# A change to a kernel

A Trainium2 kernel in raw Bass. Each change is traced through the code before it is run; then its result is given, and at the end why.

## The inputs

From the reference program:

~~~python
kernel_name = 'mk_gps_d2_gnn_r32_4f9cf1'
~~~

The reference program's inputs, by name, type and shape:

~~~text
x: float32 [3125, 256]
src: int32 [50000]
dst: int32 [50000]
edge_type_2: int32 [50000]
L0_gnn_W: float32 [3, 2, 256, 256]
L0_gnn_bias: float32 [3, 256]
L0_gnn_loop_w: float32 [3, 256, 256]
L0_gnn_ln_gamma: float32 [3, 256]
L0_gnn_ln_beta: float32 [3, 256]
L0_mix_kln_weight: float32 [8, 1, 32]
L0_mix_kln_bias: float32 [8, 1, 32]
L0_mix_vln_weight: float32 [8, 1, 32]
L0_mix_vln_bias: float32 [8, 1, 32]
L0_ffn_W_fx: float32 [256, 512]
L0_ffn_b_fx: float32 [512]
L0_ffn_W_x: float32 [256, 512]
L0_ffn_b_x: float32 [512]
L0_ffn_W_slice: float32 [64, 64]
L0_ffn_b_slice: float32 [64]
L0_ffn_W_q: float32 [64, 64]
L0_ffn_W_k: float32 [64, 64]
L0_ffn_W_v: float32 [64, 64]
L0_ffn_W_out: float32 [512, 256]
L0_ffn_b_out: float32 [256]
L0_ffn_temperature: float32 [1, 8, 1, 1]
L1_gnn_weight: float32 [256, 256]
L1_gnn_attn_l: float32 [4, 64]
L1_gnn_attn_r: float32 [4, 64]
L1_mix_w_norm1: float32 [256]
L1_mix_w_qkv: float32 [256, 768]
L1_mix_w_out: float32 [256, 256]
L1_mix_b_out: float32 [256]
L1_mix_w_norm2: float32 [256]
L1_ffn_gamma: float32 [256]
L1_ffn_beta: float32 [256]
L1_ffn_Wr: float32 [256, 8]
L1_ffn_br: float32 [8]
L1_ffn_W1: float32 [8, 256, 512]
L1_ffn_b1: float32 [8, 512]
L1_ffn_W2: float32 [8, 512, 256]
L1_ffn_b2: float32 [8, 256]
~~~

## The kernel

This version passes the check below. Parts that the changes do not touch are left out, as marked.

~~~python
from contextlib import ExitStack
import concourse.bass as bass
from concourse import mybir
ALU = mybir.AluOpType
ACT = mybir.ActivationFunctionType
AX = mybir.AxisListType
F32 = mybir.dt.float32
F16 = mybir.dt.float16
I32 = mybir.dt.int32
U32 = mybir.dt.uint32
N = 3125
D = 256
E = 50000
WIN = 25
P = N // WIN
RELS = 2
LAYERS = 3
EC = E // P
SLOT = 128
TILES = (E + WIN * (SLOT - 1)) // SLOT
RING = 16
HALF = RING // 2
TILES += -TILES % RING
HEADS = 8
HC = D // HEADS
SD = 64
INNER = HEADS * SD
GH, GD = 4, 64
EXPERTS, HID = 8, 512
# ... lines 30 to 33 left out
class Order:
    def __init__(self, engine, semaphore, tile=0, per=0):
        self.engine, self.semaphore, self.start, self.per, self.k = engine, semaphore, tile * per, per, 0
    def then(self, instruction):
        instruction.then_inc(self.semaphore, 1)
        self.k += 1
        self.engine.wait_ge(self.semaphore, self.start + self.k)
    def close(self):
        assert self.k == self.per, (self.k, self.per)
def wait_from(engine, semaphore, value):
# ... lines 44 to 63 stand in the diff
    def __init__(self, nc, A, out, keep):
        self.nc, self.A, self.out, self.keep = nc, A, out, keep
        self.X = self.sb(keep, "X", [P, WIN, D])
        self.ident = self.sb(keep, "ident", [128, 128])
        self.tri = self.sb(keep, "tri", [128, 128])
        self.ones = self.sb(keep, "ones", [128, 128])
        self.iota = self.sb(keep, "iota", [128, TILES], F16)
# ... lines 71 to 73 left out
        self.rstd = self.sb(keep, "rstd", [P, WIN])
        self.nmr = self.sb(keep, "nmr", [P, WIN])
        self.stats = self.sb(keep, "stats", [P, WIN, 6])
        self.fin = self.sb(keep, "fin", [P, 4, WIN])
        self.banks = [keep.enter_context(nc.psum_tensor(f"bank{i}", [128, 512], F32)) for i in range(8)]
        self.sems = []
    def sb(self, scope, name, shape, dt=F32):
        return scope.enter_context(self.nc.sbuf_tensor(name, shape, dt))
    def sem(self, *names):
        got = [self.nc.alloc_semaphore(name=n) for n in names]
        self.sems += got
        return got[0] if len(got) == 1 else got
# ... lines 86 to 89 left out
    def normalised(self, out, t):
        return self.nc.vector.tensor_scalar(out, self.X[:, t, :], col(self.rstd, t), col(self.nmr, t), ALU.mult, ALU.add)
    def finish_stats(self, order, var_ready, std_ready, base=0):
        v, fin = self.nc.vector, self.fin
        m0, s0, m1, s1 = (self.stats[:, :, i] for i in (1, 2, 4, 5))
        mean2, d, s, var = (fin[:, i, :] for i in range(4))
# ... lines 96 to 100 left out
        order.then(v.scalar_tensor_tensor(out=var, in0=s, scalar=1.0 / D, in1=d, op0=ALU.mult, op1=ALU.add))
# ... lines 102 to 109 left out
def row_bcast(vector, rows):
    return vector.unsqueeze(0).to_broadcast([rows, vector.shape[0]])
def load_stage(c):
    nc, A = c.nc, c.A
    x_landed, landed, order_s, var_ready, std_ready = c.sem("x_landed", "consts_landed", "load_order", "load_var", "load_std")
    with nc.Block() as block:
        @block.gpsimd
        def _(pool):
            pool.dma_start(c.X[:, :, :], A["x"].rearrange("(p t) d -> p t d", t=WIN)).then_inc(x_landed, 16)
        @block.sync
        def _(sp):
            pairs = [(c.ident, "c_ident"), (c.tri, "c_tri"), (c.iota, "c_iota"), (c.iota_f, "c_iota_f"),
                     (c.blocks, "c_blocks"), (c.heads, "c_heads")]
            for buffer, name in pairs:
                sp.dma_start(buffer[:, :], A[name]).then_inc(landed, 16)
            sp.wait_ge(landed, 16 * len(pairs))
# ... lines 126 to 136 left out
        def _(act):
            c.root(act, var_ready, std_ready)
def mix0_stage(c, mixer):
    nc, A = c.nc, c.A
    with ExitStack() as scope:
        def sb(*a):
            return c.sb(scope, *a)
# ... lines 144 to 150 left out
        landed, order_s, xc_ready, sq_ready, ss_ready, std_ready, z_ready, z_used, zeroed, g_ready = c.sem(
            *("mx_" + n for n in ("landed", "order", "xc_ready", "sq_ready", "ss_ready", "std_ready", "z_ready", "z_used", "zeroed", "g_ready")))
# ... lines 153 to 156 left out
            def _(sp):
                with nc.allow_non_contiguous_dma(reason="512 floats, once"):
                    for i, n in enumerate(("L0_mix_kln_weight", "L0_mix_kln_bias")):
                        sp.dma_start(kcol[:, :, i], A[n].rearrange("(a h) o e -> (h o e) a", a=2)).then_inc(landed, 16)
                for i, n in enumerate(("L0_mix_vln_weight", "L0_mix_vln_bias")):
                    sp.dma_start(vrow[:, i, :], row_bcast(A[n].rearrange("h o e -> (h o e)"), 128)).then_inc(landed, 16)
# ... lines 163 to 183 left out
                def step(t, b):
                    wait_from(dve, z_used, t - 1)
                    for k in range(2):
                        last = v.tensor_tensor(z[:, b, k, 0:128].rearrange("p (h e) -> p h e", e=HC),
                                               xc[:, t, k * 128:(k + 1) * 128].rearrange("p (h e) -> p h e", e=HC),
                                               rz[:, bass.ds(t * HEADS + 4 * k, 4)].unsqueeze(2).to_broadcast([P, 4, HC]), ALU.mult)
                        last.then_inc(z_ready, 1)
# ... lines 191 to 206 left out
            def _(act):
                act.wait_ge(xc_ready, 1)
                nc.scalar.activation(sq[:, :, :], xc[:, :, :], ACT.Square).then_inc(sq_ready, 1)
                act.wait_ge(ss_ready, 1)
                nc.scalar.activation(rz[:, :], rz[:, :], ACT.Sqrt).then_inc(std_ready, 1)
# ... lines 212 to 214 left out
                def step(t, b):
                    pe.wait_ge(z_ready, 2 * t + 2)
                    for k in range(2):
                        zk = z[:, b, k, :]
                        nc.tensor.matmul(c.banks[0][:, 129 * k:129 * k + 129], zk[:, 0:128], zk, start=False, stop=False, skip_group_check=True)
                        last = nc.tensor.matmul(c.banks[1][:, 128 * k:128 * k + 128], c.ones[0:P, :], zk[:, 0:128], start=False, stop=False, skip_group_check=True)
                    last.then_inc(z_used, 1)
# ... lines 222 to 224 left out
def sort_stage(c, slot_row, slot_dst, slot_win):
    nc, A = c.nc, c.A
    with ExitStack() as scope:
        def sb(name, shape, dt=F32):
            return c.sb(scope, "so_" + name, shape, dt)
        masks = sb("masks", [P, WIN, EC], F16)
        raw = sb("raw", [P, 3, EC], I32)
        win, row, rank, code_hi, code_lo, tmp, tile_of, row_of, zero = (
            sb(n, [P, EC])[:, :] for n in ("win", "row", "rank", "code_hi", "code_lo", "tmp", "tile_of", "row_of", "zero"))
        scans = sb("scans", [P, 2, EC])
        counts, ntile, base = sb("counts", [P, WIN]), sb("ntile", [P, WIN]), sb("base", [P, WIN])
        cum, own = sb("cum", [P, WIN + 1]), sb("own", [1, TILES])
        landed, order_s, counted, summed = c.sem("so_landed", "so_order", "so_counted", "so_summed")
        with nc.Block() as block:
            @block.sync
            def _(sp):
                for i, n in enumerate(("dst", "src", "edge_type_2")):
                    sp.dma_start(raw[:, i, :], A[n].rearrange("(p j) -> p j", j=EC)).then_inc(landed, 16)
            @block.vector
            def _(dve):
# ... lines 245 to 282 left out
                for w in range(WIN - 1):
                    order.then(v.scalar_tensor_tensor(out=own[:, :], in0=c.iota[0:1, :], scalar=cum[0:1, w + 1:w + 2], in1=own[:, :], op0=ALU.is_ge, op1=ALU.add))
                order.then(v.tensor_copy(slot_win[:, :], own[:, :]))
            @block.tensor
            def _(pe):
                pe.wait_ge(counted, WIN)
# ... lines 289 to 314 stand in the diff
                order.then(v.tensor_copy(lo, c.banks[1][:, 0:TILES]))
                order.then(v.tensor_scalar(mid, lo, 1.0 / 128, -63.5 / 128, ALU.mult, ALU.add))
                order.then(v.tensor_scalar(mid, mid, ROUND, ROUND, ALU.add, ALU.subtract))
                order.then(v.scalar_tensor_tensor(out=lo, in0=mid, scalar=-128.0, in1=lo, op0=ALU.mult, op1=ALU.add))
# ... lines 319 to 335 stand in the diff
    n_ = lambda name: f"me{layer}_{name}"
    with ExitStack() as scope:
# ... lines 338 to 350 stand in the diff
            def _(sp):
                for r in range(RELS):
# ... lines 353 to 359 stand in the diff
                    sp.wait_ge(y_ready, t + 1)
                    sp.dma_start(ty[:, :, t, :], y[:, b, :].rearrange("p (r d) -> p r d", r=RELS)).then_inc(y_stored[b], 16)
                over_tiles(sp, step)
                sp.wait_ge(y_stored[0], 16 * (WIN // 2 + 1))
                sp.wait_ge(y_stored[1], 16 * (WIN // 2))
            @block.vector
# ... lines 366 to 399 stand in the diff
                    c.root(act, var_ready, std_ready)
                def copy_t(t, b):
                    if not first:
                        act.wait_ge(n_ready, t + 1)
                        nc.scalar.activation(h[:, b, :], h[:, b, :], ACT.Relu).then_inc(h_ready, 1)
                    act.wait_ge(turned, t + 1)
                    wait_from(act, products, t - 1)
                    nc.scalar.activation(hT[:, b, :, :], c.banks[b][:, 0:256].rearrange("p (k n) -> p k n", k=2)[:, :, 0:P], ACT.Copy).then_inc(t_ready, 1)
                def copy_y(t, b):
                    act.wait_ge(products, t + 1)
# ... lines 410 to 416 stand in the diff
                    pe.wait_ge(h_ready, t + 1)
                    wait_from(pe, t_ready, t - 1)
                    for k in range(2):
                        last = nc.tensor.transpose(c.banks[b][:, k * 128:k * 128 + P], h[:, b, k * 128:(k + 1) * 128], c.ident[0:P, 0:P])
                    last.then_inc(turned, 1)
                def multiply(t, b):
                    pe.wait_ge(t_ready, t + 1)
                    wait_from(pe, y_ready, t - 1)
                    wait_from(pe, kept, t - 1)
                    for k in range(2):
# ... lines 427 to 442 stand in the diff
    with ExitStack() as scope:
        def sb(name, shape, dt=F32):
            return c.sb(scope, n_(name), shape, dt)
        index = sb("index", [128, 2, HALF], I32)
        got, hot = sb("got", [128, RING, D]), sb("hot", [128, 4, P])
        index_ready, released, summed, hot_ready, added, zeroed = c.sem(
            *(n_(n) for n in ("index_ready", "released", "summed", "hot_ready", "added", "zeroed")))
        gathered = [c.sem(n_(f"gathered{g}")) for g in range(RING)]
        with nc.Block() as block:
# ... lines 452 to 460 stand in the diff
                                                     bass.IndirectOffsetOnAxis(ap=index[:, k, g:g + 1], axis=0)).then_inc(gathered[k * HALF + g], 16)
                half(0, 0)
                half(HALF, 1)
# ... lines 464 to 469 stand in the diff
                    pe.wait_ge(hot_ready, s + g + 1)
                    wait_from(pe, added, s + g - 3)
                    pe.wait_ge(gathered[g], s + 16)
                    nc.tensor.matmul(c.banks[g % 4][0:P, 0:D], hot[:, g % 4, :], got[:, g, :], start=True, stop=True).then_inc(summed, 1)
                for g in range(RING):
# ... lines 475 to 484 left out
                def add(s, g):
                    w = dve.value_load(slot_win[0:1, bass.ds(s + g, 1)], min_val=0, max_val=WIN - 1)
                    dve.wait_ge(summed, s + g + 1)
                    wait_from(dve, added, s + g)
                    v.tensor_tensor(aggr[:, bass.ds(w, 1), :].rearrange("p o d -> p (o d)"), aggr[:, bass.ds(w, 1), :].rearrange("p o d -> p (o d)"),
                                    c.banks[g % 4][0:P, 0:D], ALU.add).then_inc(added, 1)
# ... lines 491 to 504 left out
    nc, A = c.nc, c.A
    with ExitStack() as scope:
        gamma, normed = c.sb(scope, "go_gamma", [P, D]), c.sb(scope, "go_normed", [P, 2, D])
        landed, order_s, var_ready, std_ready, x_order, var2_ready, std2_ready, added = c.sem(
            *("go_" + n for n in ("landed", "order", "var", "std", "x_order", "var2", "std2", "added")))
        with nc.Block() as block:
            @block.sync
            def _(sp):
                sp.dma_start(gamma[:, :], row_bcast(A["L0_gnn_ln_gamma"][LAYERS - 1], P)).then_inc(landed, 16)
# ... lines 514 to 537 left out
            def _(act):
                c.root(act, var_ready, std_ready)
                c.root(act, var2_ready, std2_ready)
STATS_STEPS = 8
def slice_stage(c):
    nc, A, banks = c.nc, c.A, c.banks
    with ExitStack() as scope:
        def sb(name, shape, dt=F32):
            return c.sb(scope, "sl_" + name, shape, dt)
# ... lines 547 to 587 left out
                def _(act):
                    for k in range(2):
                        act.wait_ge(turned, 4 * k + 4)
                        nc.scalar.activation(w_xT[:, :, k * 128:k * 128 + 128], banks[k][:, :].rearrange("p (a n) -> p a n", a=4), ACT.Copy).then_inc(copied, 1)
# ... lines 592 to 607 left out
        with ExitStack() as s1:
            def qb(name, shape, dt=F32):
                return c.sb(s1, "sla_" + name, shape, dt)
            h, hT = qb("h", [P, 2, D]), qb("hT", [128, 2, 2, P])
            e, w = qb("e", [P, 2, INNER]), qb("w", [P, 2, INNER])
            peak, total = qb("peak", [P, 2, HEADS]), qb("total", [P, 2, HEADS])
            order_s, h_ready, turned, t_ready, logits, e_ready, exped, r_ready, w_ready, w_kept, pooled = c.sem(
                *("sla_" + n for n in ("order", "h_ready", "turned", "t_ready", "logits", "e_ready", "exped", "r_ready", "w_ready", "w_kept", "pooled")))
            by_head = "p (h g) -> p h g"
            with nc.Block() as block:
                @block.vector
                def _(dve):
# ... lines 620 to 622 left out
                    def make_h(t, b):
                        wait_from(dve, pooled, t - 1)
                        c.normalised(h[:, b, :], t).then_inc(h_ready, 1)
                    def softmax(t, b):
# ... lines 627 to 629 left out
                        order.then(v.tensor_reduce(peak[:, b, :], p, AX.X, ALU.max))
                        wait_from(dve, w_ready, t - 1)
                        v.tensor_tensor(eb, p, peak[:, b, :].unsqueeze(2).to_broadcast([P, HEADS, SD]), ALU.subtract).then_inc(e_ready, 1)
# ... lines 633 to 639 stand in the diff
                        pool.wait_ge(r_ready, t + 1)
                        wait_from(pool, pooled, t - 1)
                        wait_from(pool, w_kept, t - 1)
                        nc.gpsimd.tensor_tensor(w[:, b, :].rearrange(by_head, h=HEADS), e[:, b, :].rearrange(by_head, h=HEADS),
                                                total[:, b, :].unsqueeze(2).to_broadcast([P, HEADS, SD]), ALU.mult).then_inc(w_ready, 1)
                    over_tiles(pool, weights)
                @block.scalar
                def _(act):
                    def copy_t(t, b):
                        act.wait_ge(turned, t + 1)
                        wait_from(act, logits, t - 1)
                        nc.scalar.activation(hT[:, b, :, :], banks[b][:, 0:256].rearrange("p (k n) -> p k n", k=2)[:, :, 0:P], ACT.Copy).then_inc(t_ready, 1)
                    def exp(t, b):
                        act.wait_ge(e_ready, t + 1)
# ... lines 654 to 660 stand in the diff
                        pe.wait_ge(h_ready, t + 1)
                        wait_from(pe, t_ready, t - 1)
# ... lines 663 to 670 left out
                    def pool_x(t, b):
                        pe.wait_ge(w_ready, t + 1)
                        for a in range(4):
                            wa = w[:, b, a * 128:(a + 1) * 128]
# ... lines 675 to 681 stand in the diff
            w_fx, b_fx = rb("w_fx", [128, 2, INNER]), rb("b_fx", [1, INNER])
# ... lines 683 to 692 left out
                def _(sp):
                    sp.dma_start(w_fx[:, :, :], A["L0_ffn_W_fx"].rearrange("(k p) n -> p k n", k=2)).then_inc(landed, 16)
                    sp.dma_start(b_fx[:, :], A["L0_ffn_b_fx"].unsqueeze(0)).then_inc(landed, 16)
                    for i, n in enumerate("qkv"):
                        sp.dma_start(w_qkv[:, i, :], A[f"L0_ffn_W_{n}"]).then_inc(landed, 16)
                    sp.dma_start(w_out[:, :, :], A["L0_ffn_W_out"].rearrange("(h c) n -> c h n", c=SD)).then_inc(landed, 16)
# ... lines 699 to 780 left out
        with ExitStack() as s3:
            w, wT = c.sb(s3, "slc_w", [P, 2, INNER]), c.sb(s3, "slc_wT", [128, 2, 4, P])
            order_s, w_ready, turned, t_ready, products, added, var_ready, std_ready = c.sem(
                *("slc_" + n for n in ("order", "w_ready", "turned", "t_ready", "products", "added", "var", "std")))
            with nc.Block() as block:
                @block.gpsimd
                def _(pool):
                    def stage(t, b):
                        wait_from(pool, turned, t - 1)
                        nc.gpsimd.tensor_copy(w[:, b, :], W[:, t, :]).then_inc(w_ready, 1)
                    over_tiles(pool, stage)
                @block.tensor
                def _(pe):
                    def turn(t, b):
# ... lines 795 to 799 left out
                    def multiply(t, b):
                        pe.wait_ge(t_ready, t + 1)
                        wait_from(pe, added, t - 1)
                        o = banks[2 + b][0:P, 0:D]
# ... lines 804 to 810 stand in the diff
                        act.wait_ge(turned, t + 1)
                        wait_from(act, products, t - 1)
                        nc.scalar.activation(wT[:, b, :, :], banks[b][:, :].rearrange("p (a n) -> p a n", a=4)[:, :, 0:P], ACT.Copy).then_inc(t_ready, 1)
                    over_tiles(act, copy_t)
# ... lines 815 to 817 left out
                    def add(t, b):
                        dve.wait_ge(products, t + 1)
                        nc.vector.tensor_tensor(c.X[:, t, :], c.X[:, t, :], banks[2 + b][0:P, 0:D], ALU.add).then_inc(added, 1)
                        dve.wait_ge(added, t + 1)
                        nc.vector.bn_stats(c.stats[:, t, :], c.X[:, t, :]).then_inc(order_s, 1)
# ... lines 823 to 827 left out
def attention_stage(c):
    nc, A, banks = c.nc, c.A, c.banks
    KV = 128 + 4
    with ExitStack() as scope:
        def sb(name, shape, dt=F32):
            return c.sb(scope, "at_" + name, shape, dt)
# ... lines 834 to 837 left out
        XTW = GD * GH + GH
# ... lines 839 to 844 left out
        with ExitStack() as s1:
# ... lines 846 to 859 left out
            with nc.Block() as block:
# ... lines 861 to 872 left out
                    def step(t, b):
                        sp.wait_ge(xt_ready, t + 1)
                        sp.dma_start(tx[:, t, :], xt[:, b, 0:XTW]).then_inc(stored[b], 16)
                        sp.dma_start(tl[:, t, :], xt[:, b, XTW:XTW + GH]).then_inc(stored[b], 16)
# ... lines 877 to 880 left out
                def _(dve):
# ... lines 882 to 897 left out
                    def make_h(t, b):
                        wait_from(dve, turned, t - 1)
                        c.normalised(h[:, b, :], t).then_inc(h_ready, 1)
                    def elu(t, b):
                        dve.wait_ge(products, t + 1)
                        wait_from(dve, kq_ready, 2 * t - 2)
                        r = col(rms, t)
# ... lines 905 to 911 stand in the diff
                        pool.wait_ge(exped, t + 1)
                        nc.gpsimd.tensor_tensor(Q[:, t, :], e[:, b, 0:D], m[:, b, 0:D], ALU.add).then_inc(kq_ready, 1)
                        wait_from(pool, summed, t - 1)
# ... lines 915 to 917 left out
                def _(act):
                    act.wait_ge(ms_ready, 1)
                    nc.scalar.activation(rms[:, :], rms[:, :], ACT.Sqrt).then_inc(rms_std, 1)
                    def copy_t(t, b):
# ... lines 922 to 924 left out
                    def spread(t, b):
                        act.wait_ge(products, t + 1)
                        wait_from(act, summed, t - 1)
                        nc.scalar.activation(v_[:, b, :, 0:128], banks[b][0:P, D:2 * D].rearrange("p (a n) -> p a n", a=2), ACT.Identity, scale=col(rms, t)).then_inc(v_ready, 1)
                        if not isinstance(t, int) or t >= 2:
                            act.wait_ge(stored[b], t * 16 - 16 * b)
# ... lines 931 to 937 stand in the diff
                    def head(t, b):
                        pe.wait_ge(h_ready, t + 1)
# ... lines 940 to 953 left out
                    def sums(t, b):
                        pe.wait_ge(kq_ready, 2 * t + 2)
                        pe.wait_ge(v_ready, t + 1)
                        for a in range(2):
# ... lines 958 to 964 stand in the diff
                return c.sb(s2, "atb_" + name, shape, dt)
            q, qT, z = rb("q", [P, 2, D]), rb("qT", [128, 2, 2, P]), rb("z", [P, 2, 2, 4])
            att, aT = rb("att", [P, 2, D]), rb("aT", [128, 2, 2, P])
            (kv_ready, q_ready, turned, t_ready, products, att_ready, turned2, t2_ready, products2, order_s, h_order, added, got_x, got_l) = c.sem(
                *("atb_" + n for n in ("kv_ready", "q_ready", "turned", "t_ready", "products", "att_ready", "turned2", "t2_ready", "products2",
                                       "order", "h_order", "added", "got_x", "got_l")))
            with nc.Block() as block:
                @block.gpsimd
                def _(pool):
                    def stage(t, b):
                        wait_from(pool, turned, t - 1)
                        nc.gpsimd.tensor_copy(q[:, b, :], Q[:, t, :]).then_inc(q_ready, 1)
# ... lines 977 to 983 left out
                def _(pe):
                    mm = nc.tensor.matmul
                    def turn(t, b):
# ... lines 987 to 996 left out
                    def out(t, b):
# ... lines 998 to 1005 left out
                        for k in range(2):
# ... lines 1007 to 1013 stand in the diff
                        act.wait_ge(turned, t + 1)
                        wait_from(act, products, t - 1)
                        nc.scalar.activation(qT[:, b, :, :], banks[b][:, 0:256].rearrange("p (k n) -> p k n", k=2)[:, :, 0:P], ACT.Copy).then_inc(t_ready, 1)
                    def copy_a(t, b):
# ... lines 1018 to 1024 stand in the diff
                    for a in range(2):
# ... lines 1026 to 1029 left out
                    def divide(t, b):
# ... lines 1031 to 1040 left out
                    def add(t, b):
                        order = Order(dve, h_order, t, 1)
                        order.then(c.normalised(H[:, t, :], t))
                        dve.wait_ge(products2, t + 1)
# ... lines 1045 to 1051 stand in the diff
            score, peak, msg, part = ub("score", [P, WIN, GH]), ub("peak", [P, WIN]), ub("msg", [P, WIN, GD]), ub("part", [P, WIN, GD])
            rs, w_n2, g = ub("rs", [P, WIN]), ub("w_n2", [P, D]), ub("g", [P, 2, D])
            scaled = ub("scaled", [P, 2, D])
            landed, order_s, s_ready, exped, ms_ready, rooted, scaled_ready, g_ready, g_used, x_order, added, var_ready, std_ready, rs_ready = c.sem(
# ... lines 1056 to 1058 left out
                def _(sp):
                    sp.dma_start(w_n2[:, :], row_bcast(A["L1_mix_w_norm2"], P)).then_inc(landed, 16)
# ... lines 1061 to 1099 left out
                def _(pool):
                    def scale(t, b):
                        pool.wait_ge(scaled_ready, t + 1)
                        wait_from(pool, added, t - 1)
                        nc.gpsimd.tensor_tensor(g[:, b, :], scaled[:, b, :], w_n2[:, :], ALU.mult).then_inc(g_ready, 1)
                    pool.wait_ge(landed, 16)
                    over_tiles(pool, scale)
# ... lines 1107 to 1112 left out
                    def scale(t, b):
                        wait_from(act, g_ready, t - 1)
                        nc.scalar.activation(scaled[:, b, :], H[:, t, :], ACT.Copy, scale=col(rs, t)).then_inc(scaled_ready, 1)
# ... lines 1116 to 1118 left out
def router(c, scope, XN, WF):
    nc, A, banks = c.nc, c.A, c.banks
    with ExitStack() as s1:
        def sb(name, shape, dt=F32):
            return c.sb(s1, "ro_" + name, shape, dt)
# ... lines 1124 to 1126 left out
        logit, top, index = sb("logit", [P, 2, EXPERTS]), sb("top", [P, 2, 8]), sb("index", [P, 2, 8], U32)
        tops, picks = sb("tops", [P, WIN, 2]), sb("picks", [P, WIN, 2])
        w1, w2, part = sb("w1", [P, WIN]), sb("w2", [P, WIN]), sb("part", [P, WIN, EXPERTS])
        (landed, order_s, h_ready, turned, t_ready, kept, logits, late_s, gap_ready, exped, passed) = c.sem(
            *("ro_" + n for n in ("landed", "order", "h_ready", "turned", "t_ready", "kept", "logits", "late", "gap", "exped", "passed")))
        with nc.Block() as block:
            @block.sync
            def _(sp):
                with nc.allow_non_contiguous_dma(reason="512 floats, once"):
                    for i, n in enumerate(("L1_ffn_gamma", "L1_ffn_beta")):
                        sp.dma_start(affine[:, i, :], A[n].rearrange("(k p) -> p k", p=128)).then_inc(landed, 16)
                sp.dma_start(w_r[:, :, :], A["L1_ffn_Wr"].rearrange("(k p) n -> p k n", k=2)).then_inc(landed, 16)
                sp.dma_start(b_r[:, :], A["L1_ffn_br"].unsqueeze(0)).then_inc(landed, 16)
            @block.vector
            def _(dve):
                v = nc.vector
                def make_h(t, b):
                    wait_from(dve, turned, t - 1)
                    c.normalised(h[:, b, :], t).then_inc(h_ready, 1)
                def best(t, b):
# ... lines 1147 to 1151 left out
                    dve.sem_inc(passed, 1)
# ... lines 1153 to 1159 stand in the diff
                order.then(v.tensor_scalar(w1[:, :], w2[:, :], 1.0, None, ALU.add))
# ... lines 1161 to 1169 left out
            def _(pool):
                def keep(t, b):
                    pool.wait_ge(t_ready, 2 * t + 2)
                    nc.gpsimd.tensor_copy(XN[:, :, bass.ds(t * P, P)], xT[:, b, :, :]).then_inc(kept, 1)
                over_tiles(pool, keep)
            @block.scalar
            def _(act):
                def copy_t(t, b):
# ... lines 1178 to 1180 left out
                    for k in range(2):
                        nc.scalar.activation(xT[:, b, k, :], banks[b][:, k * 128:k * 128 + P], ACT.Identity,
                                             bias=affine[:, 1, k:k + 1], scale=affine[:, 0, k:k + 1]).then_inc(t_ready, 1)
# ... lines 1184 to 1188 left out
            def _(pe):
                def turn(t, b):
# ... lines 1191 to 1195 left out
                def route(t, b):
                    pe.wait_ge(t_ready, 2 * t + 2)
                    wait_from(pe, order_s, 5 * t - 9)
                    o = banks[2 + b][0:P, 0:EXPERTS]
                    for k in range(2):
# ... lines 1201 to 1207 stand in the diff
    with ExitStack() as scope:
        def sb(name, shape, dt=F32):
            return c.sb(scope, "ex_" + name, shape, dt)
# ... lines 1211 to 1216 left out
        landed, up, hid_ready, down, added, stored = c.sem(*("ex_" + n for n in ("landed", "up", "hid_ready", "down", "added", "stored")))
# ... lines 1218 to 1298 left out
            slot_row = c.sb(graph, "slot_row", [128, TILES], I32)
# ... lines 1300 to 1302 left out
            aggr, selfp = c.sb(graph, "aggr", [P, WIN, D]), c.sb(graph, "selfp", [P, WIN, D])
# ... lines 1304 to 1314 left out
    head = np.arange(128) // HC
# ... lines 1316 to 1336 left out
~~~

## The check

Each version is built for the chip and then run in the instruction-level simulator with its race detector on. The run must end, and the outputs must be finite and agree with the reference within bounds. A version can fail by a data race, a semaphore race, a deadlock, NaN or inf, wrong values, a read of memory that it has not written, or a refusal by the build. The simulator fills memory that was never written with NaN and refuses most reads of bytes that still belong to an earlier tile.

## Change 1, to the kernel above

~~~diff
--- before.py
+++ after.py
@@ -44,20 +44,21 @@
     if isinstance(value, int) and value <= 0:
         return
     engine.wait_ge(semaphore, value)
-def over_tiles(engine, step, ahead=None, count=WIN):
-    def both(t, b):
-        if ahead and not (isinstance(t, int) and t == count - 1):
-            ahead(t + 1, 1 - b)
-        step(t, b)
-    if ahead:
-        ahead(0, 0)
-    both(0, 0)
-    both(1, 1)
-    with engine.Fori(2, count - 1 - count % 2, 2) as i:
-        both(i, 0)
-        both(i + 1, 1)
-    if count % 2:
-        both(count - 1, 0)
+def over_tiles(engine, *steps, count=WIN):
+    steps = [s if isinstance(s, tuple) else (s, 0) for s in steps]
+    most = max(lead for _, lead in steps)
+    def round_(t, b, python):
+        for step, lead in steps:
+            if not python or 0 <= t + lead < count:
+                step(t + lead, (b + lead) % 2)
+    for t in range(-most, 2):
+        round_(t, t % 2, True)
+    pairs = (count - most - 2) // 2
+    with engine.Fori(2, 2 + 2 * pairs - 1, 2) as i:
+        round_(i, 0, False)
+        round_(i + 1, 1, False)
+    for t in range(2 + 2 * pairs, count):
+        round_(t, t % 2, True)
 def col(ap, t):
     return ap[:, bass.ds(t, 1)]
 class Chip:
@@ -289,26 +290,33 @@
                 nc.tensor.matmul(c.banks[0][0:P, 0:WIN], c.ones[0:P, 0:P], counts[:, :], start=True, stop=True)
                 nc.tensor.matmul(c.banks[1][0:P, 0:WIN], c.tri[0:P, 0:P], counts[:, :], start=True, stop=True).then_inc(summed, 1)
         G = 4
-        hot_hi, hot_lo = sb("hot_hi", [P, G, SLOT], F16), sb("hot_lo", [P, G, SLOT], F16)
-        hot_tile = sb("hot_tile", [P, G, TILES], F16)
+        rows16, hi16, lo16 = (sb(n, [P, EC], F16) for n in ("rows16", "hi16", "lo16"))
+        hot_row, hot_hi, hot_lo = (sb(n, [P, 2, G, SLOT], F16) for n in ("hot_row", "hot_hi", "hot_lo"))
+        hot_tile = sb("hot_tile", [P, 2, G, TILES], F16)
         hi, lo, mid = (sb(n, [128, TILES])[:, :] for n in ("hi", "lo", "mid"))
-        hots_ready, hots_used, zeroed, moved, move_order = c.sem("hots_ready", "hots_used", "mv_zeroed", "mv_moved", "mv_order")
+        cast_s, rows_ready, tiles_ready, hi_ready, lo_ready, hots_used, zeroed, moved, move_order = c.sem(
+            *("mv_" + n for n in ("cast", "rows_ready", "tiles_ready", "hi_ready", "lo_ready", "hots_used", "zeroed", "moved", "order")))
+        QUADS = EC // G
+        wide = [P, G, SLOT]
         with nc.Block() as block:
             @block.vector
             def _(dve):
                 v = nc.vector
                 v.memset(c.banks[0][:, :], 0.0).then_inc(zeroed, 1)
                 v.memset(c.banks[1][:, :], 0.0).then_inc(zeroed, 1)
-                def hots(j, g):
-                    wait_from(dve, hots_used, j - (G - 1))
-                    v.tensor_scalar(hot_tile[:, g, :], c.iota[0:P, :], col(tile_of, j), None, ALU.is_equal)
-                    v.tensor_scalar(hot_hi[:, g, :], c.iota[0:P, 0:SLOT], col(row_of, j), col(code_hi, j), ALU.is_equal, ALU.mult)
-                    v.tensor_scalar(hot_lo[:, g, :], c.iota[0:P, 0:SLOT], col(row_of, j), col(code_lo, j), ALU.is_equal, ALU.mult).then_inc(hots_ready, 1)
-                for g in range(G):
-                    hots(g, g)
-                with dve.Fori(G, EC - G + 1, G) as j:
+                for to, of in ((rows16, row_of), (hi16, code_hi), (lo16, code_lo)):
+                    v.tensor_copy(to[:, :], of).then_inc(cast_s, 1)
+                dve.wait_ge(cast_s, 3)
+                def hots(q, b):
+                    wait_from(dve, hi_ready, G * q - G)
+                    wait_from(dve, lo_ready, q - 1)
+                    v.tensor_tensor(hot_row[:, b, :, :], c.iota[0:P, 0:SLOT].unsqueeze(1).to_broadcast(wide),
+                                    rows16[:, bass.ds(q * G, G)].unsqueeze(2).to_broadcast(wide), ALU.is_equal).then_inc(rows_ready, 1)
+                    wait_from(dve, hots_used, q - 1)
                     for g in range(G):
-                        hots(j + g, g)
+                        last = v.tensor_scalar(hot_tile[:, b, g, :], c.iota[0:P, :], col(tile_of, q * G + g), None, ALU.is_equal)
+                    last.then_inc(tiles_ready, 1)
+                over_tiles(dve, hots, count=QUADS)
                 dve.wait_ge(moved, 1)
                 order = Order(dve, move_order)
                 order.then(v.tensor_copy(hi, c.banks[0][:, 0:TILES]))
@@ -319,17 +327,35 @@
                 order.then(v.tensor_scalar(slot_dst[:, :], lo, -1.0, None, ALU.add))
                 order.then(v.scalar_tensor_tensor(out=hi, in0=hi, scalar=8.0, in1=mid, op0=ALU.mult, op1=ALU.add))
                 order.then(v.tensor_copy(slot_row[:, :], hi))
+            @block.scalar
+            def _(act):
+                def codes(q, b):
+                    act.wait_ge(rows_ready, q + 1)
+                    wait_from(act, hots_used, q - 1)
+                    for g in range(G):
+                        nc.scalar.activation(hot_hi[:, b, g, :], hot_row[:, b, g, :], ACT.Copy, scale=col(code_hi, q * G + g)).then_inc(hi_ready, 1)
+                over_tiles(act, codes, count=QUADS)
+            @block.gpsimd
+            def _(pool):
+                def codes(q, b):
+                    pool.wait_ge(rows_ready, q + 1)
+                    wait_from(pool, hots_used, q - 1)
+                    nc.gpsimd.tensor_tensor(hot_lo[:, b, :, :], hot_row[:, b, :, :], lo16[:, bass.ds(q * G, G)].unsqueeze(2).to_broadcast(wide), ALU.mult).then_inc(lo_ready, 1)
+                pool.wait_ge(cast_s, 3)
+                over_tiles(pool, codes, count=QUADS)
             @block.tensor
             def _(pe):
                 pe.wait_ge(zeroed, 2)
-                def add(j, g):
-                    pe.wait_ge(hots_ready, j + 1)
-                    nc.tensor.matmul(c.banks[0][:, 0:TILES], hot_hi[:, g, :], hot_tile[:, g, :], start=False, stop=False, skip_group_check=True)
-                    nc.tensor.matmul(c.banks[1][:, 0:TILES], hot_lo[:, g, :], hot_tile[:, g, :], start=False, stop=False, skip_group_check=True).then_inc(hots_used, 1)
-                with pe.Fori(0, EC - G + 1, G) as j:
+                def add(q, b):
+                    pe.wait_ge(tiles_ready, q + 1)
+                    pe.wait_ge(lo_ready, q + 1)
                     for g in range(G):
-                        add(j + g, g)
-                pe.wait_ge(hots_used, EC)
+                        pe.wait_ge(hi_ready, G * q + g + 1)
+                        nc.tensor.matmul(c.banks[0][:, 0:TILES], hot_hi[:, b, g, :], hot_tile[:, b, g, :], start=False, stop=False, skip_group_check=True)
+                        last = nc.tensor.matmul(c.banks[1][:, 0:TILES], hot_lo[:, b, g, :], hot_tile[:, b, g, :], start=False, stop=False, skip_group_check=True)
+                    last.then_inc(hots_used, 1)
+                over_tiles(pe, add, count=QUADS)
+                pe.wait_ge(hots_used, QUADS)
                 pe.sem_inc(moved, 1)
 def message_stage(c, layer, aggr, selfp, mixer, table_y):
     nc, A, first = c.nc, c.A, layer == 0
@@ -338,13 +364,14 @@
         def sb(name, shape, dt=F32):
             return c.sb(scope, n_(name), shape, dt)
         w_rel, w_self = sb("w_rel", [128, 2, RELS * D]), sb("w_self", [128, 2, D])
-        bias = sb("bias", [1, 2, D])
+        bias = sb("bias", [P, 2, D])
         gamma = sb("gamma", [P, D])
-        h, normed = sb("h", [P, 2, D]), sb("normed", [P, 2, D])
+        h, normed, own = sb("h", [P, 2, D]), sb("normed", [P, 2, D]), sb("own", [P, 2, D])
+        loads = RELS + 3 + (not first)
         hT, y = sb("hT", [128, 2, 2, P]), sb("y", [P, 2, RELS * D])
         ty = table_y.rearrange("(r p t) d -> p r t d", r=RELS, t=WIN)
-        landed, order_s, var_ready, std_ready, n_ready, h_ready, turned, t_ready, products, y_ready, kept = c.sem(
-            *(n_(n) for n in ("landed", "order", "var", "std", "n_ready", "h_ready", "turned", "t_ready", "products", "y_ready", "kept")))
+        landed, order_s, var_ready, std_ready, n_ready, h_ready, turned, t_ready, products, y_ready, kept, normed_s, scaled_s, bias_s = c.sem(
+            *(n_(n) for n in ("landed", "order", "var", "std", "n_ready", "h_ready", "turned", "t_ready", "products", "y_ready", "kept", "normed", "scaled", "bias")))
         y_stored = [c.sem(n_(f"y_stored{i}")) for i in range(2)]
         with nc.Block() as block:
             @block.sync
@@ -353,7 +380,7 @@
                     sp.dma_start(w_rel[:, :, r * D:(r + 1) * D], A["L0_gnn_W"][layer, r].rearrange("(k p) n -> p k n", k=2)).then_inc(landed, 16)
                 sp.dma_start(w_self[:, :, :], A["L0_gnn_loop_w"][layer].rearrange("(k p) n -> p k n", k=2)).then_inc(landed, 16)
                 for i, n in enumerate(("L0_gnn_bias", "L0_gnn_ln_beta")):
-                    sp.dma_start(bias[:, i, :], A[n][layer].unsqueeze(0)).then_inc(landed, 16)
+                    sp.dma_start(bias[:, i, :], row_bcast(A[n][layer], P)).then_inc(landed, 16)
                 if not first:
                     sp.dma_start(gamma[:, :], row_bcast(A["L0_gnn_ln_gamma"][layer - 1], P)).then_inc(landed, 16)
                 def step(t, b):
@@ -366,34 +393,45 @@
             def _(dve):
                 v = nc.vector
                 if not first:
-                    dve.wait_ge(landed, 96)
                     with dve.Fori(0, WIN) as t:
                         v.bn_stats(c.stats[:, t, :], aggr[:, t, :]).then_inc(order_s, 1)
                     dve.wait_ge(order_s, WIN)
                     order = Order(dve, order_s)
                     order.k = WIN
                     c.finish_stats(order, var_ready, std_ready)
-                    start = order.k
-                def make_h(t, b):
+                def first_h(t, b):
                     wait_from(dve, turned, t - 1)
-                    if first:
-                        c.normalised(h[:, b, :], t).then_inc(h_ready, 1)
-                        return
-                    order = Order(dve, order_s, t, 2)
-                    order.start = order.start + start
-                    order.then(v.tensor_scalar(normed[:, b, :], aggr[:, t, :], col(c.rstd, t), col(c.nmr, t), ALU.mult, ALU.add))
-                    order.then(v.tensor_tensor(normed[:, b, :], normed[:, b, :], gamma[:, :], ALU.mult))
+                    c.normalised(h[:, b, :], t).then_inc(h_ready, 1)
+                def norm(t, b):
+                    wait_from(dve, n_ready, t - 1)
+                    v.tensor_scalar(normed[:, b, :], aggr[:, t, :], col(c.rstd, t), col(c.nmr, t), ALU.mult, ALU.add).then_inc(normed_s, 1)
+                def scale(t, b):
+                    dve.wait_ge(normed_s, t + 1)
+                    v.tensor_tensor(normed[:, b, :], normed[:, b, :], gamma[:, :], ALU.mult).then_inc(scaled_s, 1)
+                def add_self(t, b):
+                    dve.wait_ge(scaled_s, t + 1)
+                    wait_from(dve, turned, t - 1)
                     v.tensor_tensor(h[:, b, :], normed[:, b, :], selfp[:, t, :], ALU.add).then_inc(n_ready, 1)
+                def norm_own(t, b):
+                    wait_from(dve, scaled_s, t - 1)
+                    c.normalised(own[:, b, :], t).then_inc(normed_s, 1)
+                def add_h(t, b):
+                    dve.wait_ge(normed_s, t + 1)
+                    v.tensor_tensor(c.X[:, t, :], c.X[:, t, :], own[:, b, :], ALU.add).then_inc(scaled_s, 1)
                 def keep(t, b):
                     dve.wait_ge(products, t + 1)
+                    last = v.tensor_tensor(selfp[:, t, :], bias[:, 0, :], c.banks[4 + b][0:P, 0:D], ALU.add)
                     if first:
-                        v.tensor_scalar(selfp[:, t, :], c.banks[4 + b][0:P, 0:D], 1.0, None, ALU.mult)
-                        v.tensor_tensor(c.X[:, t, :], c.X[:, t, :], h[:, b, :], ALU.add).then_inc(order_s, 1)
-                        dve.wait_ge(order_s, t + 1)
-                        v.tensor_tensor(c.X[:, t, :], c.X[:, t, :], c.banks[4 + b][0:P, D:2 * D], ALU.add).then_inc(kept, 1)
-                    else:
-                        v.tensor_scalar(selfp[:, t, :], c.banks[4 + b][0:P, 0:D], 1.0, None, ALU.mult).then_inc(kept, 1)
-                over_tiles(dve, keep, make_h)
+                        dve.wait_ge(scaled_s, t + 1)
+                        last = v.tensor_tensor(c.X[:, t, :], c.X[:, t, :], c.banks[4 + b][0:P, D:2 * D], ALU.add)
+                    last.then_inc(kept, 1)
+                dve.wait_ge(landed, 16 * loads)
+                v.tensor_tensor(bias[:, 0, :], bias[:, 0, :], bias[:, 1, :], ALU.add).then_inc(bias_s, 1)
+                dve.wait_ge(bias_s, 1)
+                if first:
+                    over_tiles(dve, (first_h, 2), (add_h, 1), (norm_own, 2), keep)
+                else:
+                    over_tiles(dve, (add_self, 2), (scale, 3), (norm, 4), keep)
             @block.scalar
             def _(act):
                 if not first:
@@ -410,7 +448,7 @@
                     if not isinstance(t, int) or t >= 2:
                         act.wait_ge(y_stored[b], t * 8 - 8 * b)
                     nc.scalar.activation(y[:, b, :], c.banks[2 + b][0:P, :], ACT.Copy).then_inc(y_ready, 1)
-                over_tiles(act, copy_y, copy_t)
+                over_tiles(act, (copy_t, 1), copy_y)
             @block.tensor
             def _(pe):
                 def turn(t, b):
@@ -427,16 +465,14 @@
                         nc.tensor.matmul(c.banks[2 + b][0:P, :], hT[:, b, k, :], w_rel[:, k, :], start=(k == 0), stop=(k == 1))
                     own = c.banks[4 + b][0:P, 0:D]
                     for k in range(2):
-                        nc.tensor.matmul(own, hT[:, b, k, :], w_self[:, k, :], start=(k == 0), stop=False, skip_group_check=True)
-                    for i in range(2):
-                        last = nc.tensor.matmul(own, c.ones[0:1, 0:P], bias[0:1, i, :], start=False, stop=(i == 1), skip_group_check=True)
+                        last = nc.tensor.matmul(own, hT[:, b, k, :], w_self[:, k, :], start=(k == 0), stop=(k == 1), skip_group_check=True)
                     if first:
                         for k in range(2):
                             last = nc.tensor.matmul(c.banks[4 + b][0:P, D + 128 * k:D + 128 * k + 128], hT[:, b, k, :], mixer[:, k, :],
                                                     start=False, stop=True, skip_group_check=True)
                     last.then_inc(products, 1)
-                pe.wait_ge(landed, 80 if first else 96)
-                over_tiles(pe, multiply, turn)
+                pe.wait_ge(landed, 16 * loads)
+                over_tiles(pe, (turn, 1), multiply)
 def gather_stage(c, layer, aggr, table_y, slot_row, slot_dst, slot_win):
     nc = c.nc
     n_ = lambda name: f"ga{layer}_{name}"
@@ -452,9 +488,7 @@
             @block.gpsimd
             def _(pool):
                 def half(s, k):
-                    wait_from(pool, summed, s - HALF)
-                    nc.gpsimd.tensor_copy(index[:, k, :], slot_row[:, bass.ds(s, HALF)]).then_inc(index_ready, 1)
-                    pool.wait_ge(index_ready, s // HALF + 1)
+                    pool.wait_ge(index_ready, s + HALF)
                     pool.sem_inc(released, 1)
                     for g in range(HALF):
                         nc.gpsimd.indirect_dma_start(got[:, k * HALF + g, :], None, table_y,
@@ -464,6 +498,16 @@
                 with pool.Fori(RING, TILES - RING + 1, RING) as s:
                     half(s, 0)
                     half(s + HALF, 1)
+            @block.scalar
+            def _(act):
+                def stage(s, k):
+                    wait_from(act, summed, s - HALF)
+                    nc.scalar.activation(index[:, k, :], slot_row[:, bass.ds(s, HALF)], ACT.Copy).then_inc(index_ready, HALF)
+                stage(0, 0)
+                stage(HALF, 1)
+                with act.Fori(RING, TILES - RING + 1, RING) as s:
+                    stage(s, 0)
+                    stage(s + HALF, 1)
             @block.tensor
             def _(pe):
                 def total(s, g):
@@ -633,7 +677,7 @@
                         dve.wait_ge(exped, t + 1)
                         order.then(v.tensor_reduce(total[:, b, :], eb, AX.X, ALU.add))
                         v.reciprocal(total[:, b, :], total[:, b, :]).then_inc(r_ready, 1)
-                    over_tiles(dve, softmax, make_h)
+                    over_tiles(dve, (make_h, 1), softmax)
                 @block.gpsimd
                 def _(pool):
                     def weights(t, b):
@@ -654,7 +698,7 @@
                         nc.scalar.activation(e[:, b, :], e[:, b, :], ACT.Exp).then_inc(exped, 1)
                         act.wait_ge(w_ready, t + 1)
                         nc.scalar.activation(W[:, t, :], w[:, b, :], ACT.Copy).then_inc(w_kept, 1)
-                    over_tiles(act, exp, copy_t)
+                    over_tiles(act, (copy_t, 1), exp)
                 @block.tensor
                 def _(pe):
                     def head(t, b):
@@ -675,7 +719,7 @@
                             nc.tensor.matmul(banks[4 + a // 2][:, (a % 2) * D:(a % 2 + 1) * D], wa, h[:, b, :], start=False, stop=False, skip_group_check=True)
                             last = nc.tensor.matmul(banks[6][:, a:a + 1], wa, c.ones[0:P, 0:1], start=False, stop=False, skip_group_check=True)
                         last.then_inc(pooled, 1)
-                    over_tiles(pe, pool_x, head)
+                    over_tiles(pe, (head, 1), pool_x)
         with ExitStack() as s2:
             def rb(name, shape, dt=F32):
                 return c.sb(s2, "slb_" + name, shape, dt)
@@ -804,7 +848,7 @@
                         for a in range(4):
                             nc.tensor.matmul(o, wT[:, b, a, :], M[:, a, :], start=(a == 0), stop=False)
                         nc.tensor.matmul(o, c.ones[0:1, 0:P], b_out[:, :], start=False, stop=True).then_inc(products, 1)
-                    over_tiles(pe, multiply, turn)
+                    over_tiles(pe, (turn, 1), multiply)
                 @block.scalar
                 def _(act):
                     def copy_t(t, b):
@@ -905,7 +949,7 @@
                         qk = banks[4 + b][0:P, :]
                         v.tensor_scalar(e[:, b, :], qk, r, 0.0, ALU.mult, ALU.min)
                         v.tensor_scalar(m[:, b, :], qk, r, 0.0, ALU.mult, ALU.max).then_inc(e_ready, 1)
-                    over_tiles(dve, elu, make_h)
+                    over_tiles(dve, (make_h, 1), elu)
                 @block.gpsimd
                 def _(pool):
                     def join(t, b):
@@ -931,7 +975,7 @@
                         nc.scalar.activation(xt[:, b, :], banks[2 + b][0:P, 0:XTW + GH], ACT.Copy).then_inc(xt_ready, 1)
                         act.wait_ge(e_ready, t + 1)
                         nc.scalar.activation(e[:, b, :], e[:, b, :], ACT.Exp).then_inc(exped, 1)
-                    over_tiles(act, spread, copy_t)
+                    over_tiles(act, (copy_t, 1), spread)
                 @block.tensor
                 def _(pe):
                     mm = nc.tensor.matmul
@@ -958,7 +1002,7 @@
                             last = mm(banks[6][:, 129 * a:129 * a + 129], k_[:, b, a * 128:a * 128 + 128], v_[:, b, a, :], start=False, stop=False, skip_group_check=True)
                         last.then_inc(summed, 1)
                     pe.wait_ge(sums_order, 1)
-                    over_tiles(pe, sums, head)
+                    over_tiles(pe, (head, 1), sums)
         H = sb("H", [P, WIN, D])
         with ExitStack() as s2:
             def rb(name, shape, dt=F32):
@@ -1007,7 +1051,7 @@
                             mm(o, aT[:, b, k, :], w_out[:, k, :], start=(k == 0), stop=False)
                         mm(o, c.ones[0:1, 0:P], b_out[:, :], start=False, stop=True).then_inc(products2, 1)
                     pe.wait_ge(kv_ready, 1)
-                    over_tiles(pe, out, turn)
+                    over_tiles(pe, (turn, 1), out)
                 @block.scalar
                 def _(act):
                     def copy_q(t, b):
@@ -1018,7 +1062,7 @@
                         act.wait_ge(turned2, t + 1)
                         wait_from(act, products2, t - 1)
                         nc.scalar.activation(aT[:, b, :, :], banks[4 + b][:, 0:256].rearrange("p (k n) -> p k n", k=2)[:, :, 0:P], ACT.Copy).then_inc(t2_ready, 1)
-                    over_tiles(act, copy_a, copy_q)
+                    over_tiles(act, (copy_q, 1), copy_a)
                 @block.vector
                 def _(dve):
                     v, order = nc.vector, Order(dve, order_s)
@@ -1045,7 +1089,7 @@
                         v.tensor_tensor(H[:, t, :], H[:, t, :], banks[6 + b][0:P, 0:D], ALU.add).then_inc(added, 1)
                         dve.wait_ge(added, t + 1)
                         v.bn_stats(c.stats[:, t, :], H[:, t, :])
-                    over_tiles(dve, add, divide)
+                    over_tiles(dve, (divide, 1), add)
         with ExitStack() as s3:
             def ub(name, shape, dt=F32):
                 return c.sb(s3, "atc_" + name, shape, dt)
@@ -1153,7 +1197,7 @@
                     order.then(v.max_index(index[:, b, :], top[:, b, :], logit[:, b, :]))
                     order.then(v.tensor_scalar(tops[:, t, :], top[:, b, 0:2], 1.0, None, ALU.mult))
                     order.then(v.tensor_scalar(picks[:, t, :], index[:, b, 0:2], 1.0, None, ALU.mult))
-                over_tiles(dve, best, make_h)
+                over_tiles(dve, (make_h, 1), best)
                 order = Order(dve, late_s)
                 v.tensor_tensor(w1[:, :], tops[:, :, 1], tops[:, :, 0], ALU.subtract).then_inc(gap_ready, 1)
                 dve.wait_ge(exped, 1)
@@ -1201,7 +1245,7 @@
                         nc.tensor.matmul(o, xT[:, b, k, :], w_r[:, k, :], start=(k == 0), stop=False)
                     nc.tensor.matmul(o, c.ones[0:1, 0:P], b_r[:, :], start=False, stop=True).then_inc(logits, 1)
                 pe.wait_ge(landed, 64)
-                over_tiles(pe, route, turn)
+                over_tiles(pe, (turn, 1), route)
 def expert_stage(c):
     nc, A, banks = c.nc, c.A, c.banks
     KH = HID // 128
~~~

### Trace

1. Hunks in order.
- `over_tiles`: steps carry a lead; prologue from `-most`, `Fori` over pairs, Python tail.
- Sort stage: new F16 `rows16`, `hi16`, `lo16`, `hot_row`; `hot_*` become `[P, 2, G, ...]`; semaphores `cast_s`, `rows_ready`, `tiles_ready`, `hi_ready`, `lo_ready`; `QUADS = 100`; ScalarE writes `hot_hi`, GpSimd `hot_lo`; banks 0, 1.
- `message_stage`: `bias` is `[P, 2, D]`, new `own`, `loads`, `normed_s`, `scaled_s`, `bias_s`; VectorE split into led steps; bias matmuls removed; banks 4+b.
- `gather_stage`: the copy into `index` moves to ScalarE; `index_ready` rises by `HALF`.
- The remaining hunks rewrite `(step, ahead)` as `((ahead, 1), step)`.

2. `over_tiles`. With `count=25`, `most=1`: `pairs=11`, `Fori(2, 23, 2)` gives i=2..22, rounds 2..23, tail round 24 with the lead step skipped. Round -1 runs `ahead(0, 0)`. This is the old order, so the rewritten call sites emit the same streams. `most=0`: `pairs=11`, rounds 2..23, tail 24. `most=2`: rounds 2..21, tail 22..24. `most=4`: `pairs=9`, rounds 2..19, highest tile 23, tail 20..24. `count=100`: `pairs=49`, rounds 2..99. The slot `(b + lead) % 2` equals tile parity. Inside the loop t is at least 2, so no register wait value is negative.

3. Sort, `hot_row[:, b]` reuse. Quad q overwrites what quad q-2 used. `hi_ready >= 4q-4` counts four ScalarE reads for each of quads 0..q-2; `lo_ready >= q-1` covers GpSimd's read of q-2. For q=2: 4 and 1. For q=99: 392 and 98. Each semaphore has one incrementing engine. Closed.

4. Sort, the other buffers. `hot_tile`, `hot_hi` and `hot_lo` each wait `hots_used >= q-1`, raised by the last matmul of quad q-2; the Trainium skill, "TensorE: Matmul & The Clock Gate", states that matmuls complete in program order. PE waits `tiles_ready`, `lo_ready` at q+1 and `hi_ready` at 4q+g+1, final value 400. `rows16` and `lo16` are read after `cast_s >= 3` on both readers. `hi16` is written and never read. `code_hi` is written in the earlier block and read by ScalarE as a fp32 scale pointer with `ACT.Copy`; the printed `scale` step of the attention stage uses that form. The old code also stored the code products in F16, so rounding is unchanged; the ranges of `row_of` and `code_lo` come from lines left out. Growth is about 8 KiB per partition; the total cannot be formed.

5. Message loads. DMAs on `landed`: 2 + 1 + 2, plus `gamma` when not first. `loads` is 5 or 6, giving 80 and 96, the old constants, each the full count. The moved VectorE wait still precedes every read of `gamma` and `bias`. `bias_s` orders the summed bias before `keep`.

6. First layer, round r: `first_h(r+2)`, `add_h(r+1)`, `norm_own(r+2)`, `keep(r)`. Does `first_h(t)` read `X[t]` before `add_h(t)` overwrites it? `add_h(t)` waits `normed_s >= t+1` from `norm_own(t)`, which stands behind `first_h(t)` on VectorE's strict FIFO queue. The read carries its own increment on `h_ready`, which VectorE does not wait on; this is a read followed two instructions later by a waited write, and the order rests on the FIFO. `own[b]` reuse is closed by `scaled_s >= t-1`. `keep` waits `scaled_s >= t+1` before its second update of `X[t]`. `h[b]` reuse waits `turned >= t-1`, and `keep` no longer reads `h`.

7. Deadlock? `first_h(r+2)` needs `turn(r)`. PE order is `turn(0)`, `turn(1)`, `multiply(0)`, `turn(2)`, `multiply(1)`. `turn(r)` follows `multiply(r-2)`, which needs `kept >= r-3`, issued in VectorE rounds before r. `keep(r)` needs `multiply(r)`, behind `turn(r+1)`, whose `h` came in round r-1. No cycle.

8. Later layers, round r: `add_self(r+2)`, `scale(r+3)`, `norm(r+4)`, `keep(r)`. `norm(t)` waits `n_ready >= t-1`, met by `add_self(t-2)` of the same round, the last reader of that `normed` slot. `scale` and `add_self` wait `normed_s` and `scaled_s` at t+1. `add_self(t)` waits `turned >= t-1`, which follows the Relu through `h_ready`. `keep(t)` overwrites `selfp[t]` after `products >= t+1`, downstream of `add_self(t)` through `n_ready`. ScalarE's `copy_t(r+1)` needs `add_self(r+1)` from round r-1; no cycle forms.

9. PSUM bank 4+b. `start=True` at k=0 clears the written-bits of the bank on the quadrants written (the Trainium skill, "PSUM — Partial Sum Buffer"); the mixer matmuls at columns D onward overwrite at k-specific columns as before. `bias[:, 0]` holds bias plus beta, the sum the removed matmuls added. `keep` has one PSUM input per instruction. In the first layer the read of columns 0:D precedes the instruction carrying `kept` on the same queue.

10. Gather, waits that left GpSimd: `wait_from(pool, summed, s - HALF)` and the wait on its own copy. `index[:, k]` reuse: ScalarE waits `summed >= s-8`, so matmuls up to slot s-9 are done, each after its `gathered[g]` wait; the gathers that read `index[k]` and the reads of `got` are finished. GpSimd inherits this through `index_ready >= s + HALF`. Data order closes. `TILES` is 53175//128 = 415, padded to 416. The copy is I32 through fp32, exact for rows below 6250; the Trainium skill does not say whether ScalarE takes I32, and no refusal follows from the printed lines.

11. `index_ready` counts: after `stage(s)` it reads s+8, so 8, 16, 24, and every wait is an exact step. One engine raises it in FIFO order. An increment of 8 on a compute instruction departs from the Trainium skill, "Trainium Kernel Development and Optimization", which gives compute semaphores an increment of 1; this is an open risk of refusal or of a semaphore complaint.

12. `pool.sem_inc(released, 1)` is a bare sequencer increment. Formerly increments 1 and 2 followed GpSimd's own copies; now increment n follows `index_ready >= 8n`. Increment 3 at s=16 still follows `summed >= 8`, through ScalarE. Increments 1 and 2 had no tie to `summed` before and have none now, so the order to a waiter is the same. No printed line waits on `released`.

13. Weighing. No certain fault follows from the printed lines. Ranked risks: the `first_h` read of `X[t]` against `add_h`, closed by `dve.wait_ge(normed_s, t + 1)` with the FIFO queue; the I32 `ACT.Copy` with increment 8; sort-stage space. The riskiest new cross-engine access, ScalarE's write of `index`, is closed by `wait_from(act, summed, s - HALF)`. The forecast is a pass.

Verdict before the run: it passes the check (chance of passing: 62 in 100).

### Result

The version passed the check.

## Why change 1 passed

A near version failed with a data race:

~~~text
RaceCondition: Single-core race (core 0)
WRITE(me1_normed) without proper synchronization with prior op READ(me1_normed) which is DVE instruction #1796, but this WRITE is only synchronized with DVE instructions through #1795.
Prior Instruction I-2511 : DVE TensorTensor wait:S[me1_scaled]>=1 out=[dt.float32@me1_h_set:[[512, 125], [1, 256]]] in=[dt.float32@me1_normed_set:[[512, 125], [1, 256]], dt.float32@selfp_set:[[6400, 125], [1, 256]]] op=AluOpType.add  update:S[me1_n_ready]++1
[cut]
~~~

From that version to this one:

~~~diff
--- before.py
+++ after.py
@@ -404,4 +404,5 @@
                     c.normalised(h[:, b, :], t).then_inc(h_ready, 1)
                 def norm(t, b):
+                    wait_from(dve, n_ready, t - 1)
                     v.tensor_scalar(normed[:, b, :], aggr[:, t, :], col(c.rstd, t), col(c.nmr, t), ALU.mult, ALU.add).then_inc(normed_s, 1)
                 def scale(t, b):
@@ -412,6 +413,8 @@
                     wait_from(dve, turned, t - 1)
                     v.tensor_tensor(h[:, b, :], normed[:, b, :], selfp[:, t, :], ALU.add).then_inc(n_ready, 1)
+                def norm_own(t, b):
+                    wait_from(dve, scaled_s, t - 1)
+                    c.normalised(own[:, b, :], t).then_inc(normed_s, 1)
                 def add_h(t, b):
-                    c.normalised(own[:, b, :], t).then_inc(normed_s, 1)
                     dve.wait_ge(normed_s, t + 1)
                     v.tensor_tensor(c.X[:, t, :], c.X[:, t, :], own[:, b, :], ALU.add).then_inc(scaled_s, 1)
@@ -427,5 +430,5 @@
                 dve.wait_ge(bias_s, 1)
                 if first:
-                    over_tiles(dve, (first_h, 2), (add_h, 1), keep)
+                    over_tiles(dve, (first_h, 2), (add_h, 1), (norm_own, 2), keep)
                 else:
                     over_tiles(dve, (add_self, 2), (scale, 3), (norm, 4), keep)
~~~

The most exposed place is the reuse of the two-slot buffer `normed` in `message_stage` for layers after the first. The round order is `(add_self, 2), (scale, 3), (norm, 4), keep`, so `norm(t)` writes the slot that `add_self(t-2)` reads two instructions earlier on VectorE.

The near version had no wait there. The message names a WRITE of `me1_normed` against READ I-2511, which waits `me1_scaled>=1`, writes `me1_h` and raises `me1_n_ready`: that is `add_self(0)`. The write is cut from the message; the printed order leaves only `norm(2)`, issued in round -2 after `scale(1)`: `scale(1)` writes the other slot, and `scale(2)` waits on `norm(2)`, which comes after the read. The `normed_s >= 2` wait in `scale(1)` reaches only `norm(1)`, issued before `add_self(0)`, which fits "through #1795" against #1796.

The deciding rule, which the message bears out: a write after a read on the same engine, here VectorE, needs a semaphore wait reaching that read or a later compute instruction of the engine, or an explicit drain; queue position is not accepted. `wait_from(dve, n_ready, t - 1)` supplies it: at t=2 it waits for 1, the increment on `add_self(0)`.

The Trainium skill, "VectorE: DVE Perf Modes", measures a same-engine read-after-write hazard only; whether this write-after-read harms a chip is not run.

The trace in hindsight. Step 8 decided it: `n_ready >= t-1` guards `normed`. One figure in step 4 is false: the sort-stage buffers grow from 5376 to 15200 bytes per partition, about 9.6 KiB and not about 8. In step 6 the instruction two places after `first_h(t)` is `norm_own(t)`; the overwrite of `X[t]` by `add_h(t)` comes a round later.

Step 6 rested "on the FIFO", which the message shows is not enough alone; the wait it quoted closes the pair, since `normed_s >= t+1` reaches `norm_own(t)`, issued after `first_h(t)`. Step 9 holds the same way: PE waits on `kept`, carried by the later instruction.

The result settles, for build and simulator only, the I32 `ACT.Copy` (step 10), the increment of 8 (step 11) and sort-stage space (step 4). Step 4 rested on left-out lines. Step 13 did not rank `normed` among the risks.

To carry over. When one engine's step is split into led stages that share a two-slot buffer, run the round order by hand and check that each overwrite waits on a semaphore raised by the slot's last reader or by a later compute instruction of that engine, or stands behind an explicit drain. The race detector did not accept queue order alone for this write-after-read on VectorE.
